# A change to a kernel

A Trainium2 kernel in raw Bass. Each change is traced through the code before it is run; then its result is given, and at the end why.

## The inputs

The reference program's inputs, by name, type and shape:

~~~text
x: float32 [4, 512, 512]
ctx_1024: float32 [4, 512, 256]
g_xattn: float32 [1]
g_ffn: float32 [1]
L0_xattn_Wq: float32 [128, 256]
L0_xattn_bq: float32 [128]
L0_xattn_Wk: float32 [128, 256]
L0_xattn_bk: float32 [128]
L0_ffn_router_w: float32 [8, 512]
L0_ffn_shared_gate: float32 [352, 512]
L0_ffn_shared_up: float32 [352, 512]
L0_ffn_shared_down: float32 [512, 352]
L0_ffn_w_gate: float32 [8, 352, 512]
L0_ffn_w_up: float32 [8, 352, 512]
L0_ffn_w_down: float32 [8, 512, 352]
~~~

## The kernel

This version passes the check below. Parts that the changes do not touch are left out, as marked.

~~~python
from contextlib import ExitStack
import concourse.bass as bass
from concourse import mybir
ALU = mybir.AluOpType
ACT = mybir.ActivationFunctionType
AX = mybir.AxisListType
F32 = mybir.dt.float32
F32R = mybir.dt.float32r
BF16 = mybir.dt.bfloat16
U32 = mybir.dt.uint32
P = 128
EPS = 1e-5
TAKEN = 1e30
TOP = 2
def at_least(eng, sem, n):
    if n > 0:
        eng.wait_ge(sem, n)
def gated_block(nc, x, xT, ctxT, small, wqk, sguT, sdT, wguT, wdT, out):
    NB, L, N = x.shape
    C = ctxT.shape[1]
    D = wqk.shape[3]
    E = wguT.shape[0]
    I = sdT.shape[0]
    LT, NT, CT = L // P, N // P, C // P
    KI = [P, P, I - 2 * P]
    IT = len(KI)
    TT = NB * LT
    TOK = TT * P
    ROW = N // 2 + 2
    DST, WT = N // 2, N // 2 + 1
    GU = 2 * I + E
    REG = P + TOK
    NE = (TOK * TOP + (P - 1) * E) // P
    SLOTS = 4
    NQ = (NE + 2) // SLOTS + 1
    SEG = NB * E
    SETTLED = [(TOK * TOP * (b + 1) // NB + (P - 1) * E) // P for b in range(NB)]
    last_b = NB - 1
    LATE = 1 << 15
    assert E * REG + P <= LATE
    HOT = 7
    ORDER = [IT - 1] + list(range(IT - 1))
    Z_BANK = [2, 3, 4, 5]
    DOWN_BANK = [6, 7, 0, 1]
    LAST_K = IT - 1
    Z_AT = [25, 33]
    ADD_AT = 24
    xg = nc.dram_tensor("xg", (E * REG + P, ROW), U32, kind="Internal").ap()
    z = nc.dram_tensor("z", (TOP * TOK + NE * P, N), BF16, kind="Internal").ap()
    with ExitStack() as ctx:
        def sb(name, shape, dt=F32):
            return ctx.enter_context(nc.sbuf_tensor(name, shape, dt))
        def sem(name):
            return ctx.enter_context(nc.semaphore(name))
        bank = [ctx.enter_context(nc.psum_tensor(f"bank{i}", [P, 512], F32)) for i in range(8)]
# ... lines 56 to 58 left out
        bq_sb, bk_sb, g_sb = small_sb[:, 0:1], small_sb[:, 1:2], small_sb[:, 2:4]
# ... lines 60 to 83 left out
        rden = sb("rden", [P, LT])
# ... lines 85 to 95 left out
        before = sb("before", [P, E, LT])
# ... lines 97 to 111 left out
        KP = NT // 2
        wgu_lo = sb("wgu_lo", [P, KP, E, 2 * I], BF16)
        top = -(-nc.sbuf_base // 32) * 32
        def place(items, start):
            made = []
            for name, shape, dt in items:
                start = -(-start // 32) * 32
                made.append(nc.alloc_sbuf_tensor_at(name, shape, dt, offset=start))
                n = 1
                for d in shape[1:]:
                    n *= d
                start += n * (2 if dt == BF16 else 4)
            assert start <= nc.sbuf_usable_end, (start, nc.sbuf_usable_end)
            return made, start
# ... lines 126 to 135 left out
        (sgu_hi, sgu_lo, sd_hi, sd_lo), att = place((
            ("sgu_hi", [P, NT, GU], F32R), ("sgu_lo", [P, NT, GU], F32R),
            ("sd_hi", [P, IT, N], F32R), ("sd_lo", [P, IT, N], F32R)), sig_end)
        (xT_raw, cx, wqk_sb, q_hi, q_lo, k_hi, k_lo, prob, xT_hi, xT_lo, probT_hi, probT_lo, lnr2), _end = place((
            ("xT_raw", [P, NT, L], F32), ("cx", [P, CT, L], F32), ("wqk_sb", [P, CT, 2, D], F32),
            ("q_hi", [P, L], F32R), ("q_lo", [P, L], F32R), ("k_hi", [P, L], F32R), ("k_lo", [P, L], F32R),
            ("prob", [P, LT, L], F32), ("xT_hi", [P, NT, L], F32R), ("xT_lo", [P, NT, L], F32R),
            ("probT_hi", [P, NT, L], F32R), ("probT_lo", [P, NT, L], F32R), ("lnr2", [P, LT, N], F32)), att)
# ... lines 144 to 167 left out
            ("is_late", [P, 1], F32), ("told", [P, 3], F32), ("diag", [P, 3, NE], F32),
            ("epack", [P, NQ], F32), ("digits", [P, NQ, 2 * SLOTS - 1], F32)), top)
        assert big_end <= lnT_end
        xtb = xt[:].rearrange("p s r -> p (s r)").bitcast(BF16).rearrange("p (s r) -> p s r", s=SLOTS)
        lnb_rows = [v[:].rearrange("p j r -> p (j r)").bitcast(BF16).rearrange("p (j r) -> p j r", j=LT)[:, :, 0:N] for v in lnb]
        def wgu(k, e, lo, n):
            return wgu_lo[:, k, e, lo:lo + n] if k < KP else wgu_hi[:, k - KP, e, lo:lo + n]
        s = {n: sem(n) for n in (
            "ctx_in ctx0a_in ctx0b_in ctx1_in w_in small_in sgu_in sd_in wgu_in wgu2_in wd_in const gates split_hi split_lo "
            "stat1 rstd1 stat2 var2 rstd2 coef ln2 proj qhi qlo t2 lnThi lnTlo xThi xTlo probT probTlo eng nmax expd rden prb tp "
            "xmm x1 base lgcopy lgT lgshift rexp pick order weight rank place placed scat scat_end all_rows late rowsb rowsb2 sgate sup sigd hid hhi hlo dm shared "
            "packed xT_in padrows padout tabs spread cxt xev cgu csig ch ct cev cy yev dchain pchain hot zsum first_in comb outd").split()}
        s_xl = [sem(f"xt_in{i}") for i in range(SLOTS)]
        s_yd = [sem(f"y_out{i}") for i in range(SLOTS)]
        s_z = [sem(f"z_in{b}") for b in range(last_b)]
        s_zl = [sem(f"z_last_in{h}") for h in range(2)]
        X_IN = [sem(f"x_in{b}") for b in range(NB)]
        def sup_at(b, c):
            return {(last_b, 0): IT * last_b, (last_b - 1, 2): IT * last_b + 1}.get((b, c), IT * b + c + 1)
        def gate_bank(b, c):
            if b == last_b:
                return bank[2 if c == 1 else 0]
            return bank[0 if c == 1 else 2]
        def up_bank(b, c):
            return bank[1 if c == 1 or (b == last_b - 1 and c == 2) else 3]
        def down_bank(b, j):
            return bank[DOWN_BANK[j] if b == last_b else 6 + j % 2]
        def lnT(b):
            return (probT_hi, probT_lo) if b == last_b else (lnT_hi, lnT_lo)
        def logit_bank(b):
            return bank[{last_b: 4, last_b - 1: 1}.get(b, 7)]
        told_at = bank[5][:, 2 * P:2 * P + 3 * NE].rearrange("p (k u) -> p k u", k=3)
        def rank_bank(b):
            return bank[{last_b: 5, last_b - 1: 0}.get(b, 6)]
        QK_BANK = 0
        def energy_bank(b, j):
            if b == last_b:
                return bank[j % 2]
            return bank[((4, 5, 6, 7), (2, 3, 4, 5), (2, 3, 0, 1))[b][j]]
        def ln2_bank(b, j):
            return bank[(6, 7, 2, 3)[j]] if b == 0 else turn_bank(False, j)
        turn_bank = lambda first, j: bank[2 + j if first else 4 + j % 2]
        hot = wgu_lo[:, 0, 0, 0:512]
        CONSTS = 22 + 2 * SLOTS - 1
        block = ctx.enter_context(nc.Block())
        @block.sync
        def _(sp):
            def load_x(b):
                sp.dma_start(acc[:, LT * b:LT * (b + 1), :], x[b].rearrange("(j p) n -> p j n", p=P)).then_inc(X_IN[b], 16)
            def load_ctx(b):
                dst, done = (cx1, "ctx1_in") if b == 1 else (cx, "ctx_in")
                sp.dma_start(dst[:], ctxT[b].rearrange("(k p) l -> p k l", p=P)).then_inc(s[done], 16)
            def load_xT(b):
                sp.dma_start(xT_raw[:], xT[b].rearrange("(k p) l -> p k l", p=P)).then_inc(s["xT_in"], 16)
            sp.dma_start(wqk_sb[:], wqk).then_inc(s["w_in"], 16)
            for k, done in enumerate(("ctx0a_in", "ctx0b_in")):
                sp.dma_start(cx[:, k, :], ctxT[0, k * P:(k + 1) * P, :]).then_inc(s[done], 16)
            load_xT(0)
            load_ctx(1)
            load_x(0)
            sp.dma_start(sgu_raw[:], sguT.rearrange("(k p) i -> p k i", p=P)).then_inc(s["sgu_in"], 16)
            for k in range(IT):
                sp.dma_start(sd_raw[0:KI[k], k, :], sdT[k * P:k * P + KI[k], :]).then_inc(s["sd_in"], 16)
            sp.wait_ge(s["proj"], 2)
            load_ctx(2)
            sp.wait_ge(s["padrows"], 1)
            for e in range(E + 1):
                sp.dma_start(xg[e * REG:e * REG + P, :], padr[:]).then_inc(s["padout"], 16)
            for b in range(1, NB):
                if b == 2:
                    sp.wait_ge(s["proj"], 6)
                    load_ctx(3)
                sp.wait_ge(s["xThi"], b)
                sp.wait_ge(s["xTlo"], b)
                load_xT(b)
                load_x(b)
# ... lines 244 to 246 left out
            sp.wait_ge(s["rowsb2"], NB)
            sp.wait_ge(s["t2"], TT)
            sp.wait_ge(s["late"], 1)
            def tile_word(u):
                both = sp.value_load(late_i[0:1, u:u + 1], min_val=LATE, max_val=3 * LATE - 1)
                return both, nc.s_assert_within(both % LATE, 0, E * REG, skip_runtime_bounds_check_because="a row of xg by the table")
            def load_tile(u):
                sp.wait_ge(s["xev"], u - SLOTS + 1)
                _, row = tile_word(u)
                sp.dma_start(xt[:, u % SLOTS, :], xg[bass.ds(row, P), :]).then_inc(s_xl[u % SLOTS], 16)
# ... lines 257 to 262 left out
            def products_out(n):
                for r in range(SLOTS):
                    sp.wait_ge(s_yd[r], 16 * len(range(r, n, SLOTS)))
            def load_z(b):
                products_out(SETTLED[b])
                for c in range(TOP):
                    sp.dma_start(z_of[b][:, c], zt[c, :, LT * b:LT * (b + 1)]).then_inc(s_z[b], 16)
            def store(t):
                sp.wait_ge(s["comb"], t + 1)
                sp.dma_start(out[t * P:(t + 1) * P, :], acc[:, t, :]).then_inc(s["outd"], 16)
# ... lines 273 to 305 left out
            def iota(t, pattern, base, mult=0):
                nc.gpsimd.iota(t, pattern, base=base, channel_multiplier=mult,
                               allow_small_or_imprecise_dtypes=True).then_inc(s["const"], 1)
# ... lines 309 to 330 left out
            def link(ins):
                chain[0] += 1
                ins.then_inc(s["pchain"], 1)
                pool.wait_ge(s["pchain"], chain[0])
            def gate(c):
                return tg[:, c:c + 1].to_broadcast([P, LT])
            def factor1(b):
                pool.wait_ge(s["stat1"], LT * (b + 1))
                link(nc.gpsimd.tensor_scalar(ve[0][:], mv[0][:, :, 1], EPS, None, ALU.add))
                link(nc.gpsimd.tensor_tensor(rs[0][:], ve[0][:], half[:], ALU.pow))
                nc.gpsimd.tensor_tensor(rs[0][:], rs[0][:], gate(0), ALU.mult).then_inc(s["rstd1"], 1)
            def factors2(b):
                pool.wait_ge(s["var2"], b + 1)
                nc.gpsimd.tensor_tensor(rs[1][:], ve[1][:], half[:], ALU.pow).then_inc(s["rstd2"], 1)
                pool.wait_ge(s["rstd2"], b + 1)
                if b:
                    pool.wait_ge(s["base"], LT * b)
                link(nc.gpsimd.tensor_tensor(grow[:], rs[1][:], gate(1), ALU.mult))
                link(nc.gpsimd.tensor_tensor(grow[:], grow[:], ones[:, 0:LT], ALU.add))
                link(nc.gpsimd.tensor_tensor(drop[:], rs[1][:], gate(2), ALU.mult))
                nc.gpsimd.tensor_tensor(drop[:], drop[:], mv[1][:, :, 0], ALU.mult).then_inc(s["coef"], 1)
            def x_low(b):
                pool.wait_ge(s["xThi"], b + 1)
                at_least(pool, s["xmm"], LT * b)
                nc.gpsimd.tensor_tensor(xT_lo[:], xT_raw[:], xT_hi[:].bitcast(F32), ALU.subtract).then_inc(s["xTlo"], 1)
            pool.wait_ge(s["xT_in"], 16)
            nc.gpsimd.tensor_copy(xT_hi[:], xT_raw[:]).then_inc(s["xThi"], 1)
# ... lines 358 to 364 left out
            def down_low():
                for k in range(IT):
                    pool.wait_ge(s["split_hi"], 2 + k)
                    nc.gpsimd.tensor_tensor(sd_lo[0:KI[k], k, :], sd_raw[0:KI[k], k, :], sd_hi[0:KI[k], k, :].bitcast(F32),
                                            ALU.subtract).then_inc(s["split_lo"], 1)
            def hidden_low(b, c):
                n = IT * b + c
                m = KI[ORDER[c]]
                pool.wait_ge(s["hhi"], n + 1)
                nc.gpsimd.tensor_tensor(hT_lo[0:m, ORDER[c], :], sig[0:m, n % 2, :], hT_hi[0:m, ORDER[c], :].bitcast(F32),
                                        ALU.subtract).then_inc(s["hlo"], 1)
            def scatter(b, c):
                pool.wait_ge(s["order"], TOP * (b + 1))
                pool.wait_ge(s["placed"], TOP * b + c + 1)
                pool.wait_ge(s["weight"], b + 1)
                pool.wait_ge(s[("rowsb", "rowsb2")[c]], b + 1)
                for j in range(LT):
                    nc.gpsimd.indirect_dma_start(
                        out=xg, out_offset=bass.IndirectOffsetOnAxis(ap=slot[:, c, j:j + 1], axis=0),
                        in_=lnb[c][:, j, :], in_offset=None).then_inc(s["scat" if b < last_b else "scat_end"], 16)
            def rows_copy(b):
                pool.wait_ge(s["ln2"], LT * (b + 1))
                if b:
                    pool.wait_ge(s["scat"], 16 * TOP * LT * b)
                nc.gpsimd.tensor_copy(lnb_rows[0], lnr2[:]).then_inc(s["rowsb"], 1)
# ... lines 390 to 428 left out
            def send(u, r):
                pool.wait_ge(s["yev"], u + 1)
                nc.gpsimd.indirect_dma_start(
                    out=z, out_offset=bass.IndirectOffsetOnAxis(ap=dest[:, u:u + 1], axis=0),
                    in_=ysb[:, r, :], in_offset=None).then_inc(s_yd[r], 16)
# ... lines 434 to 436 left out
        def _(pe):
            def turn(src, dst):
                for k in range(NT):
                    mm = pe.transpose(dst[:, k * P:(k + 1) * P], src[:, k * P:(k + 1) * P], ident[:])
                return mm
            def three(dst, a_hi, a_lo, b_hi, b_lo, first, last_):
                pe.matmul(dst, a_lo, b_hi, start=first, stop=False)
                pe.matmul(dst, a_hi, b_lo, start=False, stop=False)
                return pe.matmul(dst, a_hi, b_hi, start=False, stop=last_)
            def project(b, n, ks=range(CT)):
                if ks[0] == 0:
                    if b == 1:
                        pe.wait_ge(s["ctx1_in"], 16)
                        pe.wait_ge(s["qlo"], 2)
                    else:
                        pe.wait_ge(s["ctx_in"], 16 * (b - 1))
                        pe.wait_ge(*((s["qlo"], 4) if b == 2 else (s["expd"], LT * b)))
                for k in ks:
                    mm = pe.matmul(bank[QK_BANK + n][:, :], wqk_sb[:, k, n, :], (cx1 if b == 1 else cx)[:, k, :], start=(k == 0), stop=(k == CT - 1))
                if ks[-1] == CT - 1:
                    mm.then_inc(s["proj"], 1)
            def project_first():
                pe.wait_ge(s["w_in"], 16)
                for k, done in enumerate(("ctx0a_in", "ctx0b_in")):
                    pe.wait_ge(s[done], 16)
                    for n in (1, 0):
                        mm = pe.matmul(bank[QK_BANK + n][:, :], wqk_sb[:, k, n, :], cx[:, k, :], start=(k == 0), stop=(k == CT - 1))
                        if k == CT - 1:
                            mm.then_inc(s["proj"], 1)
            def energy(b, j):
                pe.wait_ge(s["qlo"], 2 * (b + 1))
                if b == 2:
                    pe.wait_ge(s["hid"], IT * (b - 1))
                elif b == last_b and j < 2:
                    pe.wait_ge(s["hid"], IT * (b - 2) + 2)
                elif b == last_b:
                    pe.wait_ge(s["expd"], LT * b + j - 1)
                tok = slice(j * P, (j + 1) * P)
                three(energy_bank(b, j)[:, :], q_hi[:, tok], q_lo[:, tok], k_hi[:], k_lo[:], True, True).then_inc(s["eng"], 1)
            def turn_prob(b, j):
                pe.wait_ge(s["prb"], LT * b + j + 1)
                if b and j >= 2:
                    pe.wait_ge(s["probTlo"], LT * b + j - 1)
                elif b:
                    pe.wait_ge(s["lnTlo"], LT * (b - 1) + j + 3)
                turn(prob[:, j], turn_bank(b == 0, j)).then_inc(s["tp"], 1)
            def mix(b, rows=range(LT)):
                pe.wait_ge(s["probTlo"], LT * (b + 1))
                pe.wait_ge(s["xTlo"], b + 1)
                for j in rows:
                    if j >= 2:
                        pe.wait_ge(s["x1"], LT * b + j - 1)
                    elif b == last_b:
                        pe.wait_ge(s["shared"], LT * (b - 2) + j + 3)
                    elif b:
                        pe.wait_ge(s["place"], b)
                    for k in range(NT):
                        mm = three(bank[6 + j % 2][:, :], xT_hi[:, k, j * P:(j + 1) * P], xT_lo[:, k, j * P:(j + 1) * P],
                                   probT_hi[:, k, :], probT_lo[:, k, :], k == 0, k == NT - 1)
                    mm.then_inc(s["xmm"], 1)
            def turn_ln2(b, j):
                pe.wait_ge(s["ln2"], LT * b + j + 1)
                if b == 0:
                    if j >= 2:
                        pe.wait_ge(s["expd"], LT + j - 1)
                elif j >= 2:
                    pe.wait_ge(s["lnTlo"], LT * b + j - 1)
                else:
                    pe.wait_ge(s["probTlo"], LT * b + j + 3)
                turn(lnr2[:, j], ln2_bank(b, j)).then_inc(s["t2"], 1)
            def turn_logits(b):
                pe.wait_ge(s["lgcopy"], b + 1)
                if b == last_b:
                    pe.wait_ge(s["lnTlo"], TT)
                elif b == last_b - 1:
                    pe.wait_ge(s["expd"], TT)
                elif b:
                    pe.wait_ge(s["shared"], LT * b)
                else:
                    pe.wait_ge(s["x1"], LT)
                for j in range(LT):
                    mm = pe.transpose(logit_bank(b)[:, j * E:(j + 1) * E], lgT[0:E, j * P:(j + 1) * P], ident[0:E, 0:E])
                mm.then_inc(s["lgT"], 1)
            def rank(b):
                pe.wait_ge(s["pick"], b + 1)
                sel = picked[:].rearrange("p j e -> p (j e)")
                pe.matmul(rank_bank(b)[:, 0:LT * E], trib[:], sel, start=True, stop=True)
                pe.matmul(rank_bank(b)[:, LT * E:2 * LT * E], onesb[:], sel, start=True, stop=True).then_inc(s["rank"], 1)
            def wide_shared(b, c, half_, ks=range(NT)):
                row = ORDER[c]
                m = KI[row] + (E if half_ and row == IT - 1 else 0)
                dst = (gate_bank, up_bank)[half_](b, c)
                hi, lo = lnT(b)
                if b == 0 and c == 0:
                    pe.wait_ge(s["split_lo"], 1)
                pe.wait_ge(s["lnTlo"], LT * (b + 1))
                if ks[0] == 0:
                    wide_free(b, c, half_)
                o_ = half_ * I + row * P
                for k in ks:
                    mm = three(dst[0:m, :], sgu_hi[:, k, o_:o_ + m], sgu_lo[:, k, o_:o_ + m],
                               hi[:, k, :], lo[:, k, :], k == 0, k == NT - 1)
                if ks[-1] == NT - 1:
                    mm.then_inc(s[("sgate", "sup")[half_]], 1)
            def wide_free(b, c, half_):
                n = IT * b + c
                if b == last_b and c == 2:
                    pe.wait_ge(*((s["sigd"], IT * b + 1) if half_ == 0 else (s["hid"], IT * b + 1)))
                elif b == last_b and c == 1:
                    pe.wait_ge(*((s["sigd"], IT * b) if half_ == 0 else (s["hid"], IT * b)))
                elif b == last_b:
                    pe.wait_ge(s["hid"], IT * (b - 1) + 2 - half_)
                elif b == last_b - 1 and c == 2:
                    pe.wait_ge(s["hid"], n if half_ else n - 1)
                elif b == last_b - 1 and c == 1:
                    pe.wait_ge(s["place"], b + 1)
                elif c == 0:
                    at_least(pe, s["hid"], IT * b)
                elif c == 1:
                    pe.wait_ge(s["qlo"], 2 * (b + 3))
                else:
                    pe.wait_ge(s["hid"], IT * b + 1)
            def down(b, j, parts=range(IT)):
# ... lines 560 to 573 left out
                    m = KI[k]
                    mm = three(dst[:, :], hT_hi[0:m, k, tok], hT_lo[0:m, k, tok],
                               sd_hi[0:m, k, :], sd_lo[0:m, k, :], c == 0, c == IT - 1 and b < last_b)
                if parts[-1] == IT - 1 and b < last_b:
                    mm.then_inc(s["dm"], 1)
            pe.wait_ge(s["hot"], 1)
            for _ in range(HOT):
                pe.matmul(bank[7][:, :], hot[:, 0:P], hot, start=True, stop=True)
            project_first()
            pe.wait_ge(s["qhi"], 2)
            pe.wait_ge(s["qlo"], 1)
            for j in range(2):
                tok = slice(j * P, (j + 1) * P)
                pe.matmul(energy_bank(0, j)[:, :], q_hi[:, tok], k_hi[:], start=True, stop=False)
                pe.matmul(energy_bank(0, j)[:, :], q_hi[:, tok], k_lo[:], start=False, stop=False)
            pe.wait_ge(s["qlo"], 2)
            for j in range(2):
                tok = slice(j * P, (j + 1) * P)
                pe.matmul(energy_bank(0, j)[:, :], q_lo[:, tok], k_hi[:], start=False, stop=True).then_inc(s["eng"], 1)
            energy(0, 2)
            energy(0, 3)
            project(1, 0)
            pe.wait_ge(s["const"], CONSTS)
            turn_prob(0, 0)
            turn_prob(0, 1)
# ... lines 599 to 681 left out
            def spread():
                pe.wait_ge(s["tabs"], 1)
                pe.matmul(told_at.rearrange("p k u -> p (k u)"), ones[:], diag[:].rearrange("p k u -> p (k u)"),
                          start=True, stop=True).then_inc(s["spread"], 1)
            def experts(q):
                w = pe.value_load(epack_i[0:1, q:q + 1], min_val=0, max_val=E ** (2 * SLOTS - 1) - 1)
                return [(w // E ** i) % E for i in range(2 * SLOTS - 1)]
            def rows_in(u, r, q):
                pe.wait_ge(s_xl[r], 16 * (q + 1))
                at_least(pe, s["xev"], u)
                for k in range(NT):
                    mm = pe.transpose(bankXT[:, k * P:(k + 1) * P], xtb[:, r, k * P:(k + 1) * P], identb[:])
                mm.then_inc(s["cxt"], 1)
            def wide(u, v, e):
                if u == 1:
                    pe.wait_ge(s["hid"], IT * NB)
                pe.wait_ge(s["xev"], u + 1)
                at_least(pe, s["ch"], u - 1)
                for half_ in range(2):
                    for k in range(NT):
                        mm = pe.matmul(bank[2 * v + half_][:, 0:I], xTb[:, v, k, :], wgu(k, bass.ds(e, 1), half_ * I, I),
                                       start=(k == 0), stop=(k == NT - 1))
                mm.then_inc(s["cgu"], 1)
            def turn_hidden(u, v):
                pe.wait_ge(s["ch"], u + 1)
                at_least(pe, s["cev"], u)
                for k in range(IT):
                    mm = pe.transpose(bankHT[:, k * P:(k + 1) * P], hrow[:, v, k * P:(k + 1) * P], identb[:])
                mm.then_inc(s["ct"], 1)
            def narrow(u, v, e):
                if u == 0:
                    pe.wait_ge(s["shared"], LT * last_b)
                pe.wait_ge(s["cev"], u + 1)
                at_least(pe, s["yev"], u - 1)
                for k in range(IT):
                    mm = pe.matmul(bank[6 + v][:, :], hTb[0:KI[k], v, k, :], wd_sb[0:KI[k], k, bass.ds(e, 1), :],
                                   start=(k == 0), stop=(k == IT - 1))
                mm.then_inc(s["cy"], 1)
            def step(q, r, ids):
                u = SLOTS * q + r
                if 2 <= u <= NE + 1:
                    turn_hidden(u - 2, r % 2)
                if u >= 3:
                    narrow(u - 3, (r - 3) % 2, ids[r])
                if u + 1 < NE:
                    rows_in(u + 1, (r + 1) % SLOTS, q + 1 if r == SLOTS - 1 else q)
                if u < NE:
                    wide(u, r % 2, ids[r + SLOTS - 1])
# ... lines 730 to 752 left out
            def routed(j):
                if j == 0:
                    pe.wait_ge(s_z[last_b - 1], 16 * TOP)
                dst = bank[Z_BANK[j]]
                pe.matmul(dst[:, :], identb[:], z_of[last_b - 1][:, 0, j, :], start=True, stop=False)
                pe.matmul(dst[:, :], identb[:], z_of[last_b - 1][:, 1, j, :], start=False, stop=True).then_inc(s["zsum"], 1)
            def routed_last(j):
                dst = down_bank(last_b, j)
                pe.wait_ge(s_zl[j // 2], 16 * TOP)
                pe.matmul(dst[:, :], identb[:], z_of[last_b][:, 0, j, :], start=False, stop=False)
                pe.matmul(dst[:, :], identb[:], z_of[last_b][:, 1, j, :], start=False, stop=True).then_inc(s["dm"], 1)
# ... lines 764 to 771 left out
        def _(act):
            def leave(dst, src, done):
                act.copy(dst, src[:, :].rearrange("p (k l) -> p k l", k=NT)).then_inc(s[done], 1)
            def qk(b):
                at_least(act, s["eng"], LT * b)
                for n, (dst, bias) in enumerate(((q_hi, bq_sb), (k_hi, bk_sb))):
                    act.wait_ge(s["proj"], 2 * b + n + 1)
                    act.activation(dst[:], bank[QK_BANK + n][:, :], ACT.Identity, bias=bias).then_inc(s["qhi"], 1)
            def x_high(b):
                act.wait_ge(s["xT_in"], 16 * (b + 1))
                at_least(act, s["xmm"], LT * b)
                act.copy(xT_hi[:], xT_raw[:]).then_inc(s["xThi"], 1)
            def soft(b, j):
                act.wait_ge(s["nmax"], LT * b + j + 1)
                at_least(act, s["tp"], LT * b)
                dst = energy_bank(0, j)[:, :] if b == 0 and j else prob[:, j, :]
                act.activation(dst, energy_bank(b, j)[:, :], ACT.Exp, bias=nmx[:, j:j + 1],
                               accum_out=den[:, j:j + 1]).then_inc(s["expd"], 1)
            def normalise(b, j):
                act.wait_ge(s["rden"], LT * b + j + 1)
                act.activation(prob[:, j, :], prob[:, j, :], ACT.Identity, bias=less_mean[:],
                               scale=rden[:, j:j + 1]).then_inc(s["prb"], 1)
            def rows_again(b):
                act.wait_ge(s["ln2"], LT * (b + 1))
                at_least(act, s["scat"], 16 * TOP * LT * b)
                act.copy(lnb_rows[1], lnr2[:]).then_inc(s["rowsb2"], 1)
            def prob_high(b, j):
                at_least(act, s["xmm"], LT * b)
                act.wait_ge(s["tp"], LT * b + j + 1)
                leave(probT_hi[:, :, j * P:(j + 1) * P], turn_bank(b == 0, j), "probT")
            def ln2_high(b, j):
                if b == 0:
                    act.wait_ge(s["split_lo"], 1)
                if b == last_b:
                    act.wait_ge(s["xmm"], TT)
                else:
                    at_least(act, s["sup"], IT * b)
                act.wait_ge(s["t2"], LT * b + j + 1)
                leave(lnT(b)[0][:, :, j * P:(j + 1) * P], ln2_bank(b, j), "lnThi")
            def gate_shared(b, c):
                n = IT * b + c
                m = KI[ORDER[c]]
                act.wait_ge(s["sgate"], n + 1)
                at_least(act, s["hlo"], n - 1)
                act.activation(sig[0:m, n % 2, :], gate_bank(b, c)[0:m, :], ACT.Sigmoid).then_inc(s["sigd"], 1)
            def hidden_high(b, c):
                n = IT * b + c
                m = KI[ORDER[c]]
                act.wait_ge(s["hid"], n + 1)
                at_least(act, s["dm"], LT * b)
                if n == 0:
                    act.wait_ge(s["split_lo"], 1 + IT)
                act.copy(hT_hi[0:m, ORDER[c], :], sig[0:m, n % 2, :]).then_inc(s["hhi"], 1)
            def logits_out(b):
                m = KI[IT - 1]
                act.wait_ge(s["sup"], sup_at(b, 0))
                at_least(act, s["lgT"], b)
                act.copy(lgT[0:E, :], up_bank(b, 0)[m:m + E, :]).then_inc(s["lgcopy"], 1)
            def add_ln2(b, j):
                act.wait_ge(s["coef"], b + 1)
                act.wait_ge(s["ln2"], LT * (b + 1))
                t = LT * b + j
                act.activation(acc[:, t, :], acc[:, t, :], ACT.Identity, bias=drop[:, j:j + 1],
                               scale=grow[:, j:j + 1]).then_inc(s["base"], 1)
            act.dma_start(small_sb[:], small).then_inc(s["small_in"], 16)
            act.wait_ge(s["small_in"], 16)
            act.activation(tg[:, 0:2], g_sb, ACT.Tanh).then_inc(s["gates"], 1)
            act.activation(tg[:, 2:3], g_sb[:, 1:2], ACT.Tanh, scale=-1.0).then_inc(s["gates"], 1)
            act.wait_ge(s["const"], CONSTS)
            act.activation(warm[:], less_mean[:], ACT.Exp)
            act.wait_ge(s["proj"], 1)
            act.activation(k_hi[:], bank[QK_BANK + 1][:, :], ACT.Identity, bias=bk_sb).then_inc(s["qhi"], 1)
            act.wait_ge(s["proj"], 2)
            act.activation(q_hi[:], bank[QK_BANK][:, :], ACT.Identity, bias=bq_sb).then_inc(s["qhi"], 1)
            soft(0, 0)
            soft(0, 1)
            normalise(0, 0)
            soft(0, 2)
            soft(0, 3)
            for j in range(LT):
                prob_high(0, j)
            qk(1)
            act.wait_ge(s["sgu_in"], 16)
            act.copy(sgu_hi[:], sgu_raw[:]).then_inc(s["split_hi"], 1)
            act.wait_ge(s["sd_in"], 16 * IT)
            for k in range(IT):
                act.copy(sd_hi[0:KI[k], k, :], sd_raw[0:KI[k], k, :]).then_inc(s["split_hi"], 1)
            def choice_exp(b):
                act.wait_ge(s["lgshift"], 2 * (b + 1))
                at_least(act, s["weight"], b)
                act.activation(rexp_sb[:], shifted[:], ACT.Exp).then_inc(s["rexp"], 1)
# ... lines 863 to 944 left out
            def sigmoid(u, v):
                act.wait_ge(s["cgu"], u + 1)
                at_least(act, s["ch"], u - 1)
                act.activation(sigc[:, v, :], bank[2 * v][:, 0:I], ACT.Sigmoid).then_inc(s["csig"], 1)
            def hidden_out(u, v):
                act.wait_ge(s["ct"], u + 1)
                at_least(act, s["cy"], u - 1)
                act.copy(hTb[:, v], bankHT[:, 0:IT * P].rearrange("p (k l) -> p k l", k=IT)).then_inc(s["cev"], 1)
            def result(u, v, slot_, q):
                act.wait_ge(s["cy"], u + 1)
                at_least(act, s_yd[slot_], 16 * q)
                act.activation(ysb[:, slot_, :], bank[6 + v][:, :], ACT.Identity, scale=wt[:, u:u + 1].bitcast(F32)).then_inc(s["yev"], 1)
            def step(q, r):
                u = SLOTS * q + r
                if 1 <= u <= NE:
                    sigmoid(u - 1, (r - 1) % 2)
                if 2 <= u <= NE + 1:
                    hidden_out(u - 2, r % 2)
                if 3 <= u:
                    result(u - 3, (r - 3) % 2, (r - 3) % SLOTS, q if r == 3 else q - 1)
# ... lines 965 to 970 left out
        def _(dve):
            V = nc.vector
            chain = [0]
            def link(ins):
                chain[0] += 1
                ins.then_inc(s["dchain"], 1)
                dve.wait_ge(s["dchain"], chain[0])
            def statistics(rows, n, b, j):
                link(V.bn_stats(out=st[n][:, j, :], in_=rows))
                V.bn_aggr(out=mv[n][:, j, :], in_=st[n][:, j, :]).then_inc(s[f"stat{n + 1}"], 1)
            def variance(b):
                dve.wait_ge(s["stat2"], LT * (b + 1))
                V.tensor_scalar(ve[1][:], mv[1][:, :, 1], EPS, None, ALU.add).then_inc(s["var2"], 1)
            def ln1_stats(b, j):
                dve.wait_ge(X_IN[b], 16)
                statistics(acc[:, LT * b + j, :], 0, b, j)
            def qk_low(b):
                for n, (dst, hi, bias) in enumerate(((q_lo, q_hi, bq_sb), (k_lo, k_hi, bk_sb))):
                    dve.wait_ge(s["qhi"], 2 * b + n + 1)
                    V.scalar_tensor_tensor(out=dst[:], in0=bank[QK_BANK + n][:, :], scalar=bias, in1=hi[:].bitcast(F32),
                                           op0=ALU.add, op1=ALU.subtract).then_inc(s["qlo"], 1)
            def row_max(b, j):
                dve.wait_ge(s["eng"], LT * b + j + 1)
                V.tensor_reduce(nmx[:, j:j + 1], energy_bank(b, j)[:, :], AX.X, ALU.max, negate=True).then_inc(s["nmax"], 1)
            def over_sum(b, j):
                dve.wait_ge(s["expd"], LT * b + j + 1)
                at_least(dve, s["prb"], LT * b)
                V.reciprocal(rden[:, j:j + 1], den[:, j:j + 1]).then_inc(s["rden"], 1)
            def centred(j):
                dve.wait_ge(s["rden"], j + 1)
                dve.wait_ge(s["prb"], j)
                V.tensor_scalar(prob[:, j, :], energy_bank(0, j)[:, :], rden[:, j:j + 1], -1.0 / N, ALU.mult, ALU.add).then_inc(s["prb"], 1)
            def residual(b, rows=range(LT)):
                dve.wait_ge(s["rstd1"], b + 1)
                early = 0 < b < last_b
                if early and rows[0] == 0:
                    ln1_stats(b + 1, 0)
                for j in rows:
                    t = LT * b + j
                    dve.wait_ge(s["xmm"], t + 1)
                    V.scalar_tensor_tensor(out=acc[:, t, :], in0=bank[6 + j % 2][:, :], scalar=rs[0][:, j:j + 1],
                                           in1=acc[:, t, :], op0=ALU.mult, op1=ALU.add).then_inc(s["x1"], 1)
                    dve.wait_ge(s["x1"], t + 1)
                    statistics(acc[:, t, :], 1, b, j)
                    if early and j + 1 < LT:
                        ln1_stats(b + 1, j + 1)
            def ln2_apply(b):
                variance(b)
                if b < last_b - 1:
                    row_max(b + 1, 0)
                    row_max(b + 1, 1)
                dve.wait_ge(s["rstd2"], b + 1)
                at_least(dve, s["t2"], LT * b)
                at_least(dve, s["rowsb"], b)
                at_least(dve, s["rowsb2"], b)
                for j in range(LT):
                    t = LT * b + j
                    V.tensor_scalar(lnr2[:, j, :], acc[:, t, :], mv[1][:, j, 0:1], rs[1][:, j:j + 1],
                                    ALU.subtract, ALU.mult).then_inc(s["ln2"], 1)
            def low(dst, hi, src, b, done_hi, done_lo, j):
                tok = slice(j * P, (j + 1) * P)
                dve.wait_ge(s[done_hi], LT * b + j + 1)
                V.tensor_tensor(dst[:, :, tok], src[:, :].rearrange("p (k l) -> p k l", k=NT),
                                hi[:, :, tok].bitcast(F32), ALU.subtract).then_inc(s[done_lo], 1)
            def prob_low(b, j):
                at_least(dve, s["xmm"], LT * b)
                low(probT_lo, probT_hi, turn_bank(b == 0, j), b, "probT", "probTlo", j)
            def ln2_low(b, j):
                if b < last_b:
                    at_least(dve, s["sup"], IT * b)
                if b == 0:
                    dve.wait_ge(s["split_lo"], 1)
                low(lnT(b)[1], lnT(b)[0], ln2_bank(b, j), b, "lnThi", "lnTlo", j)
            def over_e(v):
                return v.rearrange("p (j a) -> p j a", a=1).to_broadcast([P, v.shape[1], E])
            def choose(b):
# ... lines 1047 to 1049 left out
                for c in range(TOP):
# ... lines 1051 to 1056 left out
                    if c == 0:
                        link(V.scalar_tensor_tensor(out=ra[1][:], in0=mask[c][:], scalar=-TAKEN, in1=lg,
                                                    op0=ALU.mult, op1=ALU.add))
                V.tensor_tensor(picked[:], mask[0][:], mask[1][:], ALU.add).then_inc(s["pick"], 1)
                V.tensor_tensor(shifted[:, :, 0:E], lg, over_e(rv[0][:]), ALU.subtract).then_inc(s["lgshift"], 1)
                V.tensor_tensor(shifted[:, :, E], rv[1][:], rv[0][:], ALU.subtract).then_inc(s["lgshift"], 1)
# ... lines 1063 to 1069 left out
            def weights(b):
                dve.wait_ge(s["rexp"], b + 1)
                link(V.tensor_reduce(rv[0][:], rexp_sb[:, :, 0:E], AX.X, ALU.add))
                link(V.reciprocal(weight_at[0], rv[0][:]))
                V.tensor_tensor(weight_at[1], weight_at[0], rexp_sb[:, :, E], ALU.mult).then_inc(s["weight"], 1)
# ... lines 1075 to 1092 left out
            def tiles_upto(b, n):
                link(V.tensor_tensor(counted[:, b:b + n, :], filled[:, b + 1:b + n + 1, :],
                                     region0[:].rearrange("p (a e) -> p a e", a=1).to_broadcast([P, n, E]), ALU.subtract))
                link(V.tensor_tensor(parts[:, 0:n * E, :],
                                     counted[:, b:b + n, :].rearrange("p b (e a) -> p (b e) a", a=1).to_broadcast([P, n * E, TT]),
                                     fill_at[:].rearrange("p (a j) -> p a j", a=1).to_broadcast([P, n * E, TT]), ALU.is_gt))
                link(V.tensor_reduce(upto_tile[:, b + 1:b + n + 1, :].rearrange("p b e -> p (b e)"), parts[:, 0:n * E, :], AX.X, ALU.add))
            def tables():
# ... lines 1101 to 1125 left out
                V.tensor_tensor(diag[:], ident[:, 0:NE].rearrange("p (a u) -> p a u", a=1).to_broadcast([P, 3, NE]),
                                told[:].rearrange("p (k a) -> p k a", a=1).to_broadcast([P, 3, NE]), ALU.mult).then_inc(s["tabs"], 1)
            def tables_rows():
                dve.wait_ge(s["spread"], 1)
                V.tensor_copy(late_i[:], told_at[:, 0, :]).then_inc(s["late"], 1)
                link(V.scalar_tensor_tensor(out=again[:], in0=told_at[:, 1, :], scalar=part[:], in1=unused_at[:],
                                            op0=ALU.is_gt, op1=ALU.mult))
            def tables_experts():
                link(V.tensor_copy(etab[:, SLOTS:SLOTS + NE], told_at[:, 2, :]))
                steps = etab[:].rearrange("p (q r) -> p q r", r=SLOTS)
                mine = powers[:].rearrange("p (a i) -> p a i", a=1)
                V.tensor_tensor(digits[:, :, 0:SLOTS - 1], steps[:, 0:NQ, 1:SLOTS],
                                mine[:, :, 0:SLOTS - 1].to_broadcast([P, NQ, SLOTS - 1]), ALU.mult)
                link(V.tensor_tensor(digits[:, :, SLOTS - 1:], steps[:, 1:NQ + 1, :],
                                     mine[:, :, SLOTS - 1:].to_broadcast([P, NQ, SLOTS]), ALU.mult))
                link(V.tensor_reduce(epack[:], digits[:], AX.X, ALU.add))
                V.tensor_copy(epack_i[:], epack[:]).then_inc(s["packed"], 1)
            def shared_hidden(b, c):
                n = IT * b + c
                m = KI[ORDER[c]]
                dve.wait_ge(s["sigd"], n + 1)
                dve.wait_ge(s["sup"], sup_at(b, c))
                V.tensor_tensor(sig[0:m, n % 2, :], sig[0:m, n % 2, :], up_bank(b, c)[0:m, :], ALU.mult).then_inc(s["hid"], 1)
            def hidden_low(b, c):
                n = IT * b + c
                k = ORDER[c]
                m = KI[k]
                dve.wait_ge(s["hhi"], n + 1)
                V.tensor_tensor(hT_lo[0:m, k, :], sig[0:m, n % 2, :], hT_hi[0:m, k, :].bitcast(F32),
                                ALU.subtract).then_inc(s["hlo"], 1)
            def shared_out(b, j):
                t = LT * b + j
                dve.wait_ge(s["dm"], t + 1)
                dve.wait_ge(s["base"], t + 1)
                V.scalar_tensor_tensor(out=acc[:, t, :], in0=down_bank(b, j)[:, :], scalar=tg[:, 1:2],
                                       in1=acc[:, t, :], op0=ALU.mult, op1=ALU.add).then_inc(s["shared"], 1)
            V.memset(hot, 0.0).then_inc(s["hot"], 1)
            dve.wait_ge(s["small_in"], 16)
            for n, (dst, hi, bias) in ((1, (k_lo, k_hi, bk_sb)), (0, (q_lo, q_hi, bq_sb))):
                dve.wait_ge(s["qhi"], 2 - n)
                V.scalar_tensor_tensor(out=dst[:], in0=bank[QK_BANK + n][:, :], scalar=bias, in1=hi[:].bitcast(F32),
                                       op0=ALU.add, op1=ALU.subtract).then_inc(s["qlo"], 1)
            row_max(0, 0)
            row_max(0, 1)
            row_max(0, 2)
            over_sum(0, 0)
            row_max(0, 3)
            for j in range(1, LT):
                over_sum(0, j)
                centred(j)
            for j in range(LT):
# ... lines 1177 to 1267 left out
            def rows_out(u, r):
                dve.wait_ge(s["cxt"], u + 1)
                at_least(dve, s["cgu"], u - 1)
                V.tensor_tensor(dest[:, u:u + 1], xt[:, r, DST:DST + 1], again[:, u:u + 1], ALU.max)
                V.tensor_copy(wt[:, u:u + 1], xt[:, r, WT:WT + 1])
                V.tensor_copy(xTb[:, r % 2], bankXT[:, 0:N].rearrange("p (k l) -> p k l", k=NT)).then_inc(s["xev"], 1)
            def hidden(u, v):
                dve.wait_ge(s["csig"], u + 1)
                at_least(dve, s["ct"], u - 1)
                V.tensor_tensor(hrow[:, v, 0:I], sigc[:, v, :], bank[2 * v + 1][:, 0:I], ALU.mult).then_inc(s["ch"], 1)
            def add_half(i):
                b, (j, c) = i // (TOP * LT), divmod(i % (TOP * LT), TOP)
                t = LT * b + j
                dve.wait_ge(s_z[b], 16 * TOP)
                dve.wait_ge(*((s["first_in"], t + 1) if c else (s["base"], t + 1)))
                V.scalar_tensor_tensor(out=acc[:, t, :], in0=z_of[b][:, c, j, :], scalar=tg[:, 1:2],
                                       in1=acc[:, t, :], op0=ALU.mult, op1=ALU.add).then_inc(s["comb" if c else "first_in"], 1)
            def step(q, r):
                u = SLOTS * q + r
                if 1 <= u <= NE:
                    hidden(u - 1, (r - 1) % 2)
                if u + 1 < NE:
                    rows_out(u + 1, (r + 1) % SLOTS)
                if ADD_AT <= u < ADD_AT + 2 * TOP * LT:
                    add_half(u - ADD_AT)
# ... lines 1293 to 1313 left out
            def add_routed(j):
                t = LT * (last_b - 1) + j
                dve.wait_ge(s["zsum"], j + 1)
                dve.wait_ge(s["base"], t + 1)
                V.scalar_tensor_tensor(out=acc[:, t, :], in0=bank[Z_BANK[j]][:, :], scalar=tg[:, 1:2],
                                       in1=acc[:, t, :], op0=ALU.mult, op1=ALU.add).then_inc(s["comb"], 1)
# ... lines 1320 to 1323 left out
def kernel(x, ctx_1024, g_xattn, g_ffn, L0_xattn_Wq, L0_xattn_bq, L0_xattn_Wk, L0_xattn_bk, L0_ffn_router_w,
# ... lines 1325 to 1329 left out
    T = lambda a: np.asarray(a).swapaxes(-1, -2)
# ... lines 1331 to 1341 left out
    args = [nc.dram_tensor(n, a.shape, mb.dt.from_np(a.dtype), kind="ExternalInput").ap() for n, a in arrays.items()]
    shape = np.asarray(x).shape
    o = nc.dram_tensor("out", (shape[0] * shape[1], shape[2]), mb.dt.float32, kind="ExternalOutput").ap()
# ... lines 1345 to 1348 left out
~~~

## The check

Each version is built for the chip and then run in the instruction-level simulator with its race detector on. The run must end, and the outputs must be finite and agree with the reference within bounds. A version can fail by a data race, a semaphore race, a deadlock, NaN or inf, wrong values, a read of memory that it has not written, or a refusal by the build. The simulator fills memory that was never written with NaN and refuses most reads of bytes that still belong to an earlier tile.

## Change 1, to the kernel above

~~~diff
--- before.py
+++ after.py
@@ -38,7 +38,7 @@
     last_b = NB - 1
     LATE = 1 << 15
     assert E * REG + P <= LATE
-    HOT = 7
+    HOT = 6
     ORDER = [IT - 1] + list(range(IT - 1))
     Z_BANK = [2, 3, 4, 5]
     DOWN_BANK = [6, 7, 0, 1]
@@ -174,7 +174,7 @@
             return wgu_lo[:, k, e, lo:lo + n] if k < KP else wgu_hi[:, k - KP, e, lo:lo + n]
         s = {n: sem(n) for n in (
             "ctx_in ctx0a_in ctx0b_in ctx1_in w_in small_in sgu_in sd_in wgu_in wgu2_in wd_in const gates split_hi split_lo "
-            "stat1 rstd1 stat2 var2 rstd2 coef ln2 proj qhi qlo t2 lnThi lnTlo xThi xTlo probT probTlo eng nmax expd rden prb tp "
+            "stat1 rstd1 stat2 var2 rstd2 coef ln2 proj qhi0 qhi qlo0 qlo t2 lnThi lnTlo xThi xTlo probT probTlo eng nmax expd rden prb prb0 tp "
             "xmm x1 base lgcopy lgT lgshift rexp pick order weight rank place placed scat scat_end all_rows late rowsb rowsb2 sgate sup sigd hid hhi hlo dm shared "
             "packed xT_in padrows padout tabs spread cxt xev cgu csig ch ct cev cy yev dchain pchain hot zsum first_in comb outd").split()}
         s_xl = [sem(f"xt_in{i}") for i in range(SLOTS)]
@@ -219,7 +219,6 @@
                 sp.dma_start(dst[:], ctxT[b].rearrange("(k p) l -> p k l", p=P)).then_inc(s[done], 16)
             def load_xT(b):
                 sp.dma_start(xT_raw[:], xT[b].rearrange("(k p) l -> p k l", p=P)).then_inc(s["xT_in"], 16)
-            sp.dma_start(wqk_sb[:], wqk).then_inc(s["w_in"], 16)
             for k, done in enumerate(("ctx0a_in", "ctx0b_in")):
                 sp.dma_start(cx[:, k, :], ctxT[0, k * P:(k + 1) * P, :]).then_inc(s[done], 16)
             load_xT(0)
@@ -474,14 +473,17 @@
                 tok = slice(j * P, (j + 1) * P)
                 three(energy_bank(b, j)[:, :], q_hi[:, tok], q_lo[:, tok], k_hi[:], k_lo[:], True, True).then_inc(s["eng"], 1)
             def turn_prob(b, j):
-                pe.wait_ge(s["prb"], LT * b + j + 1)
+                if b or j == 0:
+                    pe.wait_ge(s["prb"], LT * (b - 1) + j + 2 if b else 1)
+                else:
+                    pe.wait_ge(s["prb0"], j)
                 if b and j >= 2:
                     pe.wait_ge(s["probTlo"], LT * b + j - 1)
                 elif b:
                     pe.wait_ge(s["lnTlo"], LT * (b - 1) + j + 3)
                 turn(prob[:, j], turn_bank(b == 0, j)).then_inc(s["tp"], 1)
             def mix(b, rows=range(LT)):
-                pe.wait_ge(s["probTlo"], LT * (b + 1))
+                pe.wait_ge(s["probT"], LT * (b + 1))
                 pe.wait_ge(s["xTlo"], b + 1)
                 for j in rows:
                     if j >= 2:
@@ -490,9 +492,18 @@
                         pe.wait_ge(s["shared"], LT * (b - 2) + j + 3)
                     elif b:
                         pe.wait_ge(s["place"], b)
-                    for k in range(NT):
-                        mm = three(bank[6 + j % 2][:, :], xT_hi[:, k, j * P:(j + 1) * P], xT_lo[:, k, j * P:(j + 1) * P],
-                                   probT_hi[:, k, :], probT_lo[:, k, :], k == 0, k == NT - 1)
+                    dst, tok = bank[6 + j % 2][:, :], slice(j * P, (j + 1) * P)
+                    if j == 0:
+                        for k in range(NT):
+                            pe.matmul(dst, xT_lo[:, k, tok], probT_hi[:, k, :], start=(k == 0), stop=False)
+                            pe.matmul(dst, xT_hi[:, k, tok], probT_hi[:, k, :], start=False, stop=False)
+                        pe.wait_ge(s["probTlo"], LT * (b + 1))
+                        for k in range(NT):
+                            mm = pe.matmul(dst, xT_hi[:, k, tok], probT_lo[:, k, :], start=False, stop=(k == NT - 1))
+                    else:
+                        for k in range(NT):
+                            mm = three(dst, xT_hi[:, k, tok], xT_lo[:, k, tok],
+                                       probT_hi[:, k, :], probT_lo[:, k, :], k == 0, k == NT - 1)
                     mm.then_inc(s["xmm"], 1)
             def turn_ln2(b, j):
                 pe.wait_ge(s["ln2"], LT * b + j + 1)
@@ -529,10 +540,20 @@
                 hi, lo = lnT(b)
                 if b == 0 and c == 0:
                     pe.wait_ge(s["split_lo"], 1)
-                pe.wait_ge(s["lnTlo"], LT * (b + 1))
                 if ks[0] == 0:
                     wide_free(b, c, half_)
                 o_ = half_ * I + row * P
+                if (c, half_) == (0, 1):
+                    pe.wait_ge(s["lnThi"], LT * (b + 1))
+                    for k in ks:
+                        pe.matmul(dst[0:m, :], sgu_lo[:, k, o_:o_ + m], hi[:, k, :], start=(k == 0), stop=False)
+                        pe.matmul(dst[0:m, :], sgu_hi[:, k, o_:o_ + m], hi[:, k, :], start=False, stop=False)
+                    pe.wait_ge(s["lnTlo"], LT * (b + 1))
+                    for k in ks:
+                        mm = pe.matmul(dst[0:m, :], sgu_hi[:, k, o_:o_ + m], lo[:, k, :], start=False, stop=(k == NT - 1))
+                    mm.then_inc(s["sup"], 1)
+                    return
+                pe.wait_ge(s["lnTlo"], LT * (b + 1))
                 for k in ks:
                     mm = three(dst[0:m, :], sgu_hi[:, k, o_:o_ + m], sgu_lo[:, k, o_:o_ + m],
                                hi[:, k, :], lo[:, k, :], k == 0, k == NT - 1)
@@ -580,13 +601,15 @@
             for _ in range(HOT):
                 pe.matmul(bank[7][:, :], hot[:, 0:P], hot, start=True, stop=True)
             project_first()
-            pe.wait_ge(s["qhi"], 2)
+            pe.wait_ge(s["qhi0"], 1)
+            for j in range(2):
+                tok = slice(j * P, (j + 1) * P)
+                pe.matmul(energy_bank(0, j)[:, :], q_hi[:, tok], k_hi[:], start=True, stop=False)
             pe.wait_ge(s["qlo"], 1)
             for j in range(2):
                 tok = slice(j * P, (j + 1) * P)
-                pe.matmul(energy_bank(0, j)[:, :], q_hi[:, tok], k_hi[:], start=True, stop=False)
                 pe.matmul(energy_bank(0, j)[:, :], q_hi[:, tok], k_lo[:], start=False, stop=False)
-            pe.wait_ge(s["qlo"], 2)
+            pe.wait_ge(s["qlo0"], 1)
             for j in range(2):
                 tok = slice(j * P, (j + 1) * P)
                 pe.matmul(energy_bank(0, j)[:, :], q_lo[:, tok], k_hi[:], start=False, stop=True).then_inc(s["eng"], 1)
@@ -833,6 +856,7 @@
                 t = LT * b + j
                 act.activation(acc[:, t, :], acc[:, t, :], ACT.Identity, bias=drop[:, j:j + 1],
                                scale=grow[:, j:j + 1]).then_inc(s["base"], 1)
+            act.dma_start(wqk_sb[:], wqk).then_inc(s["w_in"], 16)
             act.dma_start(small_sb[:], small).then_inc(s["small_in"], 16)
             act.wait_ge(s["small_in"], 16)
             act.activation(tg[:, 0:2], g_sb, ACT.Tanh).then_inc(s["gates"], 1)
@@ -842,7 +866,8 @@
             act.wait_ge(s["proj"], 1)
             act.activation(k_hi[:], bank[QK_BANK + 1][:, :], ACT.Identity, bias=bk_sb).then_inc(s["qhi"], 1)
             act.wait_ge(s["proj"], 2)
-            act.activation(q_hi[:], bank[QK_BANK][:, :], ACT.Identity, bias=bq_sb).then_inc(s["qhi"], 1)
+            act.activation(q_hi[:, 0:2 * P], bank[QK_BANK][:, 0:2 * P], ACT.Identity, bias=bq_sb).then_inc(s["qhi0"], 1)
+            act.activation(q_hi[:, 2 * P:L], bank[QK_BANK][:, 2 * P:L], ACT.Identity, bias=bq_sb).then_inc(s["qhi"], 1)
             soft(0, 0)
             soft(0, 1)
             normalise(0, 0)
@@ -994,12 +1019,11 @@
                 V.tensor_reduce(nmx[:, j:j + 1], energy_bank(b, j)[:, :], AX.X, ALU.max, negate=True).then_inc(s["nmax"], 1)
             def over_sum(b, j):
                 dve.wait_ge(s["expd"], LT * b + j + 1)
-                at_least(dve, s["prb"], LT * b)
+                at_least(dve, s["prb"], b and LT * (b - 1) + 1)
                 V.reciprocal(rden[:, j:j + 1], den[:, j:j + 1]).then_inc(s["rden"], 1)
             def centred(j):
                 dve.wait_ge(s["rden"], j + 1)
-                dve.wait_ge(s["prb"], j)
-                V.tensor_scalar(prob[:, j, :], energy_bank(0, j)[:, :], rden[:, j:j + 1], -1.0 / N, ALU.mult, ALU.add).then_inc(s["prb"], 1)
+                V.tensor_scalar(prob[:, j, :], energy_bank(0, j)[:, :], rden[:, j:j + 1], -1.0 / N, ALU.mult, ALU.add).then_inc(s["prb0"], 1)
             def residual(b, rows=range(LT)):
                 dve.wait_ge(s["rstd1"], b + 1)
                 early = 0 < b < last_b
@@ -1161,10 +1185,14 @@
                                        in1=acc[:, t, :], op0=ALU.mult, op1=ALU.add).then_inc(s["shared"], 1)
             V.memset(hot, 0.0).then_inc(s["hot"], 1)
             dve.wait_ge(s["small_in"], 16)
-            for n, (dst, hi, bias) in ((1, (k_lo, k_hi, bk_sb)), (0, (q_lo, q_hi, bq_sb))):
-                dve.wait_ge(s["qhi"], 2 - n)
-                V.scalar_tensor_tensor(out=dst[:], in0=bank[QK_BANK + n][:, :], scalar=bias, in1=hi[:].bitcast(F32),
-                                       op0=ALU.add, op1=ALU.subtract).then_inc(s["qlo"], 1)
+            dve.wait_ge(s["qhi"], 1)
+            V.scalar_tensor_tensor(out=k_lo[:], in0=bank[QK_BANK + 1][:, :], scalar=bk_sb, in1=k_hi[:].bitcast(F32),
+                                   op0=ALU.add, op1=ALU.subtract).then_inc(s["qlo"], 1)
+            dve.wait_ge(s["qhi"], 2)
+            V.scalar_tensor_tensor(out=q_lo[:, 0:2 * P], in0=bank[QK_BANK][:, 0:2 * P], scalar=bq_sb,
+                                   in1=q_hi[:, 0:2 * P].bitcast(F32), op0=ALU.add, op1=ALU.subtract).then_inc(s["qlo0"], 1)
+            V.scalar_tensor_tensor(out=q_lo[:, 2 * P:L], in0=bank[QK_BANK][:, 2 * P:L], scalar=bq_sb,
+                                   in1=q_hi[:, 2 * P:L].bitcast(F32), op0=ALU.add, op1=ALU.subtract).then_inc(s["qlo"], 1)
             row_max(0, 0)
             row_max(0, 1)
             row_max(0, 2)
~~~

### Trace

1. The diff, hunk by hunk.
   - `HOT` goes from 7 to 6: warm-up matmuls into bank 7.
   - New semaphores `qhi0`, `qlo0`, `prb0`.
   - The `wqk` load moves from the SP queue to the ACT queue, still `w_in`.
   - `turn_prob` waits on `prb` or `prb0` with new counts.
   - `mix` starts after `probT` and, for j = 0, waits for `probTlo` between two k loops (bank 6).
   - `wide_shared` for (c, half_) = (0, 1) starts after `lnThi` and waits for `lnTlo` later (`up_bank(b, 0)`).
   - First energies: waits `qhi0`, `qlo`, `qlo0` (banks 4, 5).
   - ACT writes `q_hi` in two halves; DVE writes `q_lo` in two halves.
   - `over_sum` and `centred` change their `prb` counts and increments.

2. `HOT` and `w_in`. Bank 7 gets six zero products with start=True, and nothing printed reads them before `energy(0, 3)` overwrites the bank. `w_in` has one increment of 16, and `project_first` waits for 16. An ACT-issued plain load is HWDGE, so the operand is legal. Both are sound.

3. Split of q. ACT order: `k_hi` (`qhi` 1), `q_hi[:, 0:256]` (`qhi0` 1), `q_hi[:, 256:512]` (`qhi` 2). Does the first energy matmul see `k_hi`, when PE waits only for `qhi0` ≥ 1? The Trainium skill's TensorE page calls ACT and DVE strict FIFO, and `rows_out` uses the same shape of cover, with one `xev` on the last of three writes. `k_hi` comes earlier in ACT's stream, so it is covered.
   DVE waits `qhi` ≥ 2 before either `q_lo` half, after ACT's last bank 0 read. PE reads tokens 0..255 of `q_lo` after `qlo0` ≥ 1. `energy(0, 2)` reads tokens 256.. after `qlo` ≥ 2. `project(1, 0)` overwrites bank 0 after `qlo` ≥ 2, the second half's increment. Batch totals stay at 2 per batch for both `qhi` and `qlo`.

4. Accumulation in banks 4 and 5. For each j, q_hi·k_hi has start=True, then q_hi·k_lo, then q_lo·k_hi with stop=True. Each bank holds one group, so no bits of another group are cleared.

5. `prb` counts. Batch 0 gives `prb` = 1 from `normalise(0, 0)` and `prb0` = 1, 2, 3 from `centred(1..3)`. For b = 1, j = 0, ACT makes `prb` 2, and `turn_prob` waits 4·0 + 0 + 2 = 2. For b = 3, j = 3 the wait is 4·2 + 5 = 13, and the total is 1 + 12 = 13. Each semaphore now has one incrementing engine.
   `over_sum(1, j)` waits `prb` ≥ 1, which covers ACT's read of `rden[:, 0]`; columns 1..3 were read by DVE in `centred`, and those reads are closed through `prb0` ≥ 3, `tp` ≥ 4 and the `expd` of `soft(1, j)`, for which `over_sum(1, j)` waits. `over_sum(3, j)` waits 9 = 1 + 8, all of batch 2. `soft(1, j)` rewrites `prob` after `tp` ≥ 4, which follows `prb0` 3. The counts agree.

6. `mix`, j = 0. The first loop reads `xT_lo`, `xT_hi`, `probT_hi` after `xTlo` and `probT`, and writes bank 6. Meanwhile DVE's `prob_low` may still read `turn_bank`: banks 2..5 for batch 0, and 4, 5 later. Neither is bank 6. Who used bank 6 before?
   - b = 0: `energy_bank(0, 2)`, last read by `centred(2)`, closed by `turn_prob(0, 2)` waiting `prb0` ≥ 2.
   - b = 1, 2: the rank and down products, closed by `place` ≥ b together with `turn_logits(1)` waiting `shared` ≥ 4.
   - b = 3: `shared` ≥ 4 + 3 = 7, so `shared_out(1, 2)` is done.

   `probT_lo` is read after the `probTlo` wait, and rows 1..3 come later in PE's stream. The group has start at k = 0 and stop at the last `probT_lo` product. Calls with partial `rows` are unseen.

7. `wide_shared` at (0, 1). Which guard did the old `lnTlo` wait give beyond the operand `lo`? The destination is `up_bank(b, 0)`, which is bank 3 for every b. `ln2_bank(b, j)` is `(6, 7, 2, 3)[j]` for b = 0, so token block 3 of batch 0 is transposed into bank 3.
   Its readers are ACT in `ln2_high(0, 3)`, which increments `lnThi` to 4, and DVE in `ln2_low(0, 3)`: `dve.wait_ge(s[done_hi], LT * b + j + 1)`, i.e. `lnThi` ≥ 4, then a `tensor_tensor` reading all of bank 3, then `lnTlo` = 4.

8. PE in the new branch for b = 0 waits `split_lo` ≥ 1, then `wide_free(0, 0, 1)`, where `c == 0` gives `at_least(pe, s["hid"], 0)`, which is no wait. Then comes `pe.wait_ge(s["lnThi"], 4)`, and the matmul `start=(k == 0)` writes `dst[0:m]` in bank 3. DVE's read and PE's write are released by the same value, `lnThi` = 4. The wait for `lnTlo` ≥ 4 comes only after the first k loop. So nothing in the printed function orders the read before the write.

9. Could another PE wait for `lnTlo` ≥ 4 stand in front? `wide_shared(0, 0, 0)` would supply it if the gate half ran first. But `sup_at` gives (3, 0) count 9, ahead of (2, 2) at 10, while `gate_shared` uses plain n + 1. For the last batch the up half therefore runs before the gate half, and the logits come from it. The split only helps if up is first elsewhere too. `turn_prob(1, 1)` waits `lnTlo` ≥ 4 and could also stand in front. The batch-0 call order lies in left-out lines 599 to 681, so this remains possible.

10. Later batches of the same branch. `ln2_bank(b, j)` for b ≥ 1 is bank 4 or 5, not 3. `energy_bank(1, 1)` and `energy_bank(2, 1)` are bank 3, with their reads earlier than `lnThi` of their stages or under `hid` waits. Batch 0 is the only collision. Also `mm.then_inc(s["sup"], 1)` no longer tests `ks[-1]`; a call with partial `ks` would count `sup` twice, and such calls are not shown.

11. Consequence. The Trainium skill's PSUM page says two engines on one bank and quadrant at once is a collision, and that tensors must be guarded by bank. Here the PE write may also replace values DVE still subtracts from.

12. Weighing. The q split, `prb` counts and `mix` close on printed lines. The batch-0 up product in bank 3 against `ln2_low(0, 3)` is unordered unless a hidden call puts an `lnTlo` wait first. The double `sup` count is a weaker possibility. The forecast is a data race on bank 3, with real doubt from the unseen PE order.

Verdict before the run: it fails with a data race (chance of passing: 35 in 100).

### Result

The version failed with a data race.

~~~text
PsumBankConflict: PSUM bank conflict (core 0): PE WRITE(bank3) and the earlier DVE READ(bank3) both use PSUM bank 3, partitions 0-31, and nothing orders them: the earlier instruction is DVE instruction #53 and engine PE is only synchronized with DVE instructions through #48.
Prior Instruction I-6583 : DVE TensorTensor wait:S[lnThi]>=4 out=[dt.float32r@lnT_lo_53_set+384:[[2048, 128], [512, 4], [1, 128]]] in=[dt.float32@bank3_set:[[512, 128], [1, 512]], dt.float32@lnT_hi_52_set+384:[[2048, 128], [512, 4], [1, 128]]] op=AluOpType.subtract  update:S[lnTlo]++1
Current Instruction I-1483 :  PE Matmult wait:S[lnThi]>=4 out=[dt.float32@bank3_set:[[512, 104], [1, 512]]] in=[dt.float32r@lnT_hi_52_set:[[2048, 128], [1, 512]], dt.float32r@sgu_lo_59_set+608:[[2848, 128], [1, 104]]] start_tensor_calc=True stop_tensor_calc=False tile_size=(128, 128) tile_position=(0, 0) 
~~~

## Trying a fix

Step 8 found this: DVE instruction #53 is `ln2_low(0, 3)` reading bank3, I-1483 is the first up product of batch 0, and PE is synchronized only through #48. The repair must supply `lnTlo` ≥ 4 before that product; later batches keep `lnThi`.

~~~diff
--- before.py
+++ after.py
@@ -545,5 +545,5 @@
                 o_ = half_ * I + row * P
                 if (c, half_) == (0, 1):
-                    pe.wait_ge(s["lnThi"], LT * (b + 1))
+                    pe.wait_ge(s["lnThi" if b else "lnTlo"], LT * (b + 1))
                     for k in ks:
                         pe.matmul(dst[0:m, :], sgu_lo[:, k, o_:o_ + m], hi[:, k, :], start=(k == 0), stop=False)
~~~

For b = 0 the wait of `lnTlo` ≥ 4 follows DVE's read of bank 3, and that read itself waited for `lnThi` ≥ 4, so `hi` is complete too. The same wait already stood later in the branch, so no new dependence closes a cycle. Batches 1 to 3 transpose through banks 4 and 5 and keep the `lnThi` wait. The remaining risks are a partial `ks` call counting `sup` twice, and left-out orders that relied on the later waits in `mix`. Chance of passing: 82 in 100.

The patched version passed the check.

The pass confirms that waiting for `lnTlo` ≥ 4 orders DVE's bank 3 read before the batch 0 up product; the patched version was not run on a chip. It cures the fault with no more order than bank 3 needs. It gives up the early start of that product in batch 0 alone; batches 1 to 3 keep the `lnThi` wait. Such a wait is not the only possible repair, so the try's "must" is too strong: an up product of batch 0 in a bank that no unfinished read still uses would need none. But exchanging the banks of `up_bank(0, 0)` and `gate_bank(0, 0)` alone would only move the question to bank 2, which `ln2_low(0, 2)` reads. No hunk was tested alone.

## Why change 1 failed

The deciding rule is that two engines on one bank and quadrant need an order; it comes from the Trainium skill's PSUM page. In the passing kernel, `pe.wait_ge(s["lnTlo"], LT * (b + 1))` before the products protected the bank. That page measured error 1004 and wrong read data when such accesses overlap, so a chip is exposed to harm. Not run on a chip.

The trace in hindsight. Steps 7 and 8 decided it. Step 6 groups `b = 1` with a guard that cannot serve it: `turn_logits(1)` needs the logits of batch 1, which need `mix(1)`, so its `shared` ≥ 4 wait can stand before `mix(2)` but not before `mix(1)`. For `mix(1)` the guard printed in `mix` for bank 6 is `place` ≥ 1. Step 12's claim that `mix` closes on printed lines is therefore too strong: where the `down` calls of batch 0 stand against `mix(1)` lies in left-out lines. This has no part in the fault.

Step 9 rested partly on a guess: "the up half therefore runs before the gate half" does not follow from `sup_at` alone, which orders up products only among themselves. The message settles the doubt for batch 0: PE's synchronisation fell short of the DVE read, so no hidden `lnTlo` ≥ 4 wait stood in front.

Step 10's worry about a doubled `sup` with partial `ks` is a second, weaker suspicion. The patched version leaves that increment as it is and passes, so the run shows no such fault.

To carry over. When a wait is moved behind instructions that it stood before, check whether it also kept their destination apart from another engine's earlier accesses, as the wait for the low half did here for bank 3. Where the banks come from tables, check each batch, the first one included.
